# A change to a kernel

A Trainium2 kernel in raw Bass. Each change is traced through the code before it is run; then its result is given, and at the end why.

## The inputs

From the reference program:

~~~python
kernel_name = 'mk_hybrid_d1_jaxref_r4_7e269e'
~~~

The reference program's inputs, by name, type and shape:

~~~text
L0_attn_a_x: float32 [2, 2048, 256]
L0_attn_a_W_attn: float32 [256, 768]
L0_attn_a_W_proj: float32 [256, 256]
L0_attn_b_Wq: float32 [256, 256]
L0_attn_b_bq: float32 [256]
L0_attn_b_Wk: float32 [256, 256]
L0_attn_b_bk: float32 [256]
L0_attn_b_Wv: float32 [256, 256]
L0_attn_b_bv: float32 [256]
L0_attn_b_Wo: float32 [256, 256]
L0_attn_b_bo: float32 [256]
L0_attn_b_gamma: float32 [256]
L0_attn_b_beta: float32 [256]
L0_ffn_w1: float32 [1024, 256]
L0_ffn_b1: float32 [1024]
L0_ffn_w2: float32 [256, 1024]
L0_ffn_b2: float32 [256]
~~~

## The kernel

This version passes the check below. Parts that the changes do not touch are left out, as marked.

~~~python
from contextlib import ExitStack
import numpy as np
import concourse.bass as bass
from concourse import mybir
ALU = mybir.AluOpType
ACT = mybir.ActivationFunctionType
AX = mybir.AxisListType
F32 = mybir.dt.float32
F32R = mybir.dt.float32r
BF16 = mybir.dt.bfloat16
P = 128
B, T, D = 2, 2048, 256
H, HD = 16, 16
FF = 1024
KT = D // P
HT = FF // P
CH = 512
NC = T // CH
TB = CH // P
GH = 4
NG = H // GH
GROUPS = B * NG
STRIP = P // GH
SQUARE = 32
SPREAD = 2
CHUNKS = B * NC
BLOCKS = T // P
SCALE = HD ** -0.5
# ... lines 29 to 34 stand in the diff
BAND = SPAN // P + 1
DECAY_COLS = (BAND + 1) * P
PV_TIME = 400.0
LEAD = {True: 0.38, False: 0.45}
# ... lines 39 to 67 left out
def setup(nc, io, keep, dram):
    with ExitStack() as ctx:
        sb = lambda n, s, d: ctx.enter_context(nc.sbuf_tensor(n, s, d))
# ... lines 71 to 76 left out
        turned = ctx.enter_context(nc.psum_tensor("w_turned", [P, 4, CH], F32))
        sem = phase_semaphores(nc, ctx, "setup")
        w_loaded, ident_ready, zeroed = sem("w_loaded"), sem("ident_ready"), sem("zeroed")
# ... lines 80 to 85 left out
        def _(sp):
            sp.dma_start(w1[:, :, :], io["w1"].rearrange("(t p) d -> p t d", p=P)).then_inc(w_loaded, 16)
            sp.dma_start(w2[:, :, :], io["w2"].rearrange("(t p) d -> p t d", p=P)).then_inc(w_loaded, 16)
            with nc.allow_non_contiguous_dma(reason="biases as columns, once"):
                sp.dma_start(keep["b1"][:, :], columns_of(io["b1"])).then_inc(const_loaded, 16)
                sp.dma_start(keep["b2"][:, :], columns_of(io["b2"])).then_inc(const_loaded, 16)
            sp.dma_start(keep["decay"][:, :], io["decay"]).then_inc(const_loaded, 16)
            sp.wait_ge(const_loaded, 48)
            sp.wait_ge(w_kept, 4)
            sp.dma_start(dram["w1s"], w1s[:, :, :].bitcast(F32)).then_inc(signs_out, 16)
            sp.wait_ge(w_kept, 8)
            sp.dma_start(dram["w2s"], w2s[:, :, :].bitcast(F32)).then_inc(signs_out, 16)
            sp.wait_ge(signs_out, 32)
        @block.gpsimd
        def _(pool):
            pool.memset(keep["late"][:, :], 0.0).then_inc(zeroed, 1)
            pool.memset(ident[:, :], 0.0).then_inc(zeroed, 1)
            pool.memset(identr[:, :].bitcast(F32), 0.0).then_inc(zeroed, 1)
            pool.memset(keep["mask_k"][:, :].bitcast(F32), 0.0).then_inc(zeroed, 1)
            pool.memset(keep["ones_strip"][:, 0:HD], 0.0).then_inc(zeroed, 1)
            pool.memset(keep["ones_strip"][:, HD:STRIP], 1.0).then_inc(zeroed, 1)
            pool.wait_ge(zeroed, 6)
            for m in (ident, identr):
                pool.affine_select(out=m[:, :], in_=m[:, :].bitcast(F32), compare_op=ALU.not_equal, fill=1.0, base=0,
                                   pattern=[[-1, P]], channel_multiplier=1).then_inc(ident_ready, 1)
            pool.affine_select(out=keep["late"][:, CH - P:CH], in_=keep["late"][:, CH - P:CH], compare_op=ALU.is_ge,
# ... lines 112 to 117 stand in the diff
            for w, s, n, tiles, alpha in ((w1, sign1, D, HT, keep["alpha1"]), (w2, sign2, FF, KT, keep["alpha2"])):
                step = 4 * (w is w2)
                below = neg[:, :, :].rearrange("p a b -> p (a b)").rearrange("p (t d) -> p t d", t=tiles)
                dve.tensor_reduce(alpha[:, :], w[:, :, :], AX.X, ALU.add,
                                  apply_absolute_value=True).then_inc(sign_step, 1)
                dve.wait_ge(sign_step, step + 1)
                dve.tensor_scalar(alpha[:, :], alpha[:, :], 1.0 / n, None, ALU.mult).then_inc(sign_step, 1)
# ... lines 125 to 130 left out
            dve.sem_inc(signs_ready, 1)
# ... lines 132 to 142 left out
        def _(pe):
            pe.wait_ge(ident_ready, 1)
            pe.wait_ge(signs_ready, 1)
            for n in range(8):
                if n >= 4:
                    pe.wait_ge(w_kept, n - 3)
                for q in range(4):
                    if n < 4:
                        kt, half = n // 2, n % 2
                        src = sign1[:, 4 * half + q, kt * P:(kt + 1) * P]
                    else:
                        ht = 2 * (n - 4) + q // 2
                        src = sign2[:, q % 2, ht * P:(ht + 1) * P]
                    mm = pe.transpose(turned[:, n % 4, q * P:(q + 1) * P], src, ident[:, :])
                mm.then_inc(w_turned, 1)
# ... lines 158 to 168 left out
def projections(nc, name, x_dram, weights, biases, v_ones, keep, dram):
    with ExitStack() as ctx:
        sb = lambda n, s, d: ctx.enter_context(nc.sbuf_tensor(f"{name}_{n}", s, d))
        ps = lambda n, s: ctx.enter_context(nc.psum_tensor(f"{name}_{n}", s, F32))
        sm = phase_semaphores(nc, ctx, name)
        wqkv = sb("wqkv", [P, KT, 3 * D], F32)
        bqk = sb("bqk", [P, 2 * KT], F32)
        bv = sb("bv", [P, D], F32)
        x = sb("x", [P, 2, TB, D], F32)
        xn = sb("xn", [P, 2, TB, D], F32)
# ... lines 179 to 186 left out
        VW = HD + v_ones
        vt = sb("vt", [P, 2, TB, H, VW], F32)
        pt = ps("pt", [P, KT, CH])
        pqk = ps("pqk", [P, 2 * KT, CH])
        pv = ps("pv", [P, TB, D])
        w_scaled = sm("w_scaled")
        w_in, x_in, chain = sm("w_in"), [sm("x_in0"), sm("x_in1")], sm("chain")
# ... lines 194 to 200 stand in the diff
        N_W = 16 * (len(weights) + 3 * bool(biases))
        @block.sync
        def _(sp):
            def load(b, c):
# ... lines 205 to 207 left out
            for src, (a, z) in weights:
                sp.dma_start(wqkv[:, :, a:z], src.rearrange("(t p) n -> p t n", p=P)).then_inc(w_in, 16)
            if biases:
                with nc.allow_non_contiguous_dma(reason="biases as columns, once"):
                    sp.dma_start(bqk[:, 0:KT], columns_of(biases[0])).then_inc(w_in, 16)
                    sp.dma_start(bqk[:, KT:M], columns_of(biases[1])).then_inc(w_in, 16)
                sp.dma_start(bv[:, :], row_of(biases[2]).to_broadcast([P, D])).then_inc(w_in, 16)
            for par in range(2):
                sp.sem_inc(stored[par], STORE)
            def store(b, c):
                G, par = NC * b + c, c % 2
                for hl, t, ready, n in ((0, qk_hi, hi_ready, M * G + M), (1, qk_lo, lo_ready, M * G + 2 * M)):
                    sp.wait_ge(ready, n)
                    dst = dram["qk"][b, hl].rearrange("q (m a) p t -> (a p) (q m) t", a=2)
                    sp.dma_start(dst[:, :, c * CH:(c + 1) * CH], t[:, par, :, :].bitcast(F32)).then_inc(stored[par], 16)
                sp.wait_ge(v_kept, G + 2)
                sp.dma_start(dram["v"][b, c][:, 0:TB * H * VW].rearrange("p (t h e) -> p t h e", t=TB, h=H),
                             vt[:, par, :, :, :]).then_inc(stored[par], 16)
            load(0, 1)
            def body(b, last):
# ... lines 228 to 237 stand in the diff
                pool.memset(vt[:, par, :, :, HD:VW], 1.0).then_inc(vt_filled, 1)
        @block.vector
        def _(dve):
            dve.sem_inc(xn_ready, 2)
            dve.sem_inc(lo_ready, M)
            dve.sem_inc(v_kept, 1)
# ... lines 244 to 263 left out
            def finish(b, c):
                G, par = NC * b + c, c % 2
                dve.wait_ge(stored[par], STORE * (2 * b + c // 2 + 1))
                for m in range(M):
                    dve.wait_ge(hi_ready, M * G + m + 1)
# ... lines 269 to 273 left out
                for t in range(TB):
                    src = pv[:, t, :].rearrange("p (h e) -> p h e", e=HD)
# ... lines 276 to 293 left out
            if v_ones:
                dve.wait_ge(vt_filled, 2)
            sequences(dve, body)
        @block.scalar
        def _(act):
            act.sem_inc(xt_ready, 1)
# ... lines 300 to 303 left out
            def body(b, last):
                for c in range(NC):
# ... lines 306 to 311 left out
                    act.wait_ge(stored[par], STORE * (2 * b + c // 2 + 1))
                    for m in range(M):
                        act.wait_ge(qk_done, M * G + m + 1)
# ... lines 315 to 323 left out
        def _(pe):
            pe.sem_inc(turned, 2)
            pe.sem_inc(v_done, 2)
            def turn(b, c):
# ... lines 328 to 330 left out
                for t in range(TB):
                    for kt in range(KT):
                        mm = pe.transpose(pt[:, kt, t * P:(t + 1) * P], xn[:, par, t, kt * P:(kt + 1) * P],
                                          keep["ident"][:, :])
                mm.then_inc(turned, 1)
            def body(b, last):
                for c in range(NC):
                    G, par = NC * b + c, c % 2
                    pe.wait_ge(xt_ready, G + 2)
                    for m in range(M):
                        pe.wait_ge(lo_ready, M * G + m + 1)
                        for kt in range(KT):
                            mm = pe.matmul(pqk[:, m, :], wqkv[:, kt, m * P:(m + 1) * P], xt[:, par, kt, :],
                                           start=(kt == 0), stop=(kt == KT - 1))
                        mm.then_inc(qk_done, 1)
# ... lines 346 to 348 left out
                    for t in range(TB):
                        for kt in range(KT):
                            mm = pe.matmul(pv[:, t, :], xt[:, par, kt, t * P:(t + 1) * P],
                                           wqkv[:, kt, 2 * D:3 * D], start=(kt == 0), stop=(kt == KT - 1))
                    mm.then_inc(v_done, 1)
# ... lines 354 to 367 left out
def attention_plan(decayed):
# ... lines 369 to 374 left out
    for number, (g, c, kb) in enumerate(order):
# ... lines 376 to 385 left out
    for number, (g, c, kb) in enumerate(order):
# ... lines 387 to 403 left out
        for cost, item in items:
            position += cost
            timed.append((position / total - lead, number, len(timed), item))
    timed += [(g + t, 2, c, ("L", g + 1, c)) for g in range(GROUPS - 1) for c, t in enumerate(FETCH)]
    return [item for _, _, _, item in sorted(timed)]
def spaced(m, decayed):
# ... lines 410 to 412 left out
    for cost, item in m:
# ... lines 414 to 418 left out
        if item[0] == "M" and item[6] in far(item[3], decayed):
            follow((1, 0.0, ("FX", *item[1:])))
        if item[0] == "MF":
            g, c = item[1:]
            follow((3, 0.0, ("MC", g, c)))
# ... lines 424 to 436 stand in the diff
        MBANKS, EBANKS = 4, 3
        wt = sb("wt", [P, buffers, GH, CH], F32)
        wd = sb("wd", [P, 2, GH, CH], F32) if decayed else None
# ... lines 440 to 445 left out
        scol, inverse = sb("scol", [P, 2, SQUARE], F32), sb("inverse", [P, 2, SQUARE], F32)
        pm, pe_, po = ps("pm", [P, MBANKS, CH]), ps("ps", [P, EBANKS, CH]), ps("po", [P, CH])
        qk_in = [[sm(f"qk_in{i}{c}") for c in range(NC)] for i in range(2)]
        m_in = [sm(f"m_in{c}") for c in range(NC)]
        v_in = [sm("v_in0"), sm("v_in1")]
        q_padded, k_padded = ([sm(f"{n}{i}") for i in range(2)] for n in ("q_padded", "k_padded"))
        m_scores, m_reduced, m_final, m_padded = (sm(n) for n in ("m_scores", "m_reduced", "m_final", "m_padded"))
        mrow_ready = sm("mrow_ready")
        e_scores, e_weights, w_decayed = sm("e_scores"), sm("e_weights"), sm("w_decayed")
        f_done, f_diff, f_factor, f_prod, f_total = (sm(n) for n in ("f_done", "f_diff", "f_factor", "f_prod", "f_total"))
        f_padded, f_turned = sm("f_padded"), sm("f_turned")
        s_in, s_out = ([sm(f"{n}{i}") for i in range(2)] for n in ("s_in", "s_out"))
# ... lines 458 to 467 stand in the diff
        E_UNITS = GH * KBS
        FARS = [c for c in range(NC) if far(c, decayed)]
        QK_LOADS = 16 * (2 * PAIRS + 1)
# ... lines 471 to 474 left out
        Y_DMAS, S_DMAS = 16, 16 * (P // SQUARE)
        def done(g, c):
            return NC * g + c + 1
        def far_left(n):
            def is_far(k):
                per = [UNITS * (c + 1) for c in range(NC)]
                k %= M_UNITS
                for c in range(NC):
                    if k < per[c]:
                        return k % (c + 1) in far(c, decayed)
# ... lines 485 to 494 stand in the diff
                sp.sem_inc(y_out[i], Y_DMAS)
                sp.sem_inc(s_out[i], 16)
            for c in range(NC):
                sp.sem_inc(m_in[c], M_DMAS)
            def load(g, c):
                par = g % 2
# ... lines 501 to 518 stand in the diff
                kind, g = item[:2]
                if kind == "L":
                    c = item[2]
                    if g > 1 and c == 0:
                        sp.wait_ge(e_scores, E_UNITS * (g - 1))
                    if g > 1 and c == NC - 1:
                        sp.wait_ge(pv_done, KBS * (g - 1) + buffers)
                    load(g, c)
# ... lines 527 to 533 stand in the diff
                          .then_inc(m_in[c], 16)
                if kind == "O":
                    c = item[2]
                    sp.wait_ge(o_kept, done(g, c) + 1)
                    if done(g, c) > 2:
                        sp.wait_ge(s_ready, done(g, c) - 2)
                    sums = y[HD:P:STRIP, c % 2, :].rearrange("j (t k i) -> j k t i", t=TB, k=P // SQUARE)
# ... lines 541 to 543 left out
                    sp.dma_start(dram["y"][g // NG, g % NG, :, c * CH:(c + 1) * CH], y[:, c % 2, :])\
                      .then_inc(y_out[c % 2], 16)
                if kind == "SU":
                    c = item[2]
                    sp.wait_ge(s_ready, done(g, c))
# ... lines 549 to 562 stand in the diff
                    kq = n // GH
                    a, z, u = band_columns(c, kb)
                    pool.wait_ge(e_weights, E_UNITS * g + n + 1 + EBANKS)
                    pool.wait_ge(pv_done, KBS * g + kq + 1 + buffers - 2)
                    pool.tensor_tensor(wd[:, kq % 2, j, a:z], wt[:, kq % buffers, j, a:z],
                                       keep["decay"][:, u:u + z - a], ALU.mult).then_inc(w_decayed, 1)
                if item[0] == "S" and not decayed:
                    _, g, n, c, kb, j = item
                    if kb < TB * c or j < GH - 1:
                        continue
                    pool.wait_ge(e_weights, E_UNITS * g + n + 1 + EBANKS)
                    pool.sem_inc(w_turn, 1)
                    block = wt[:, n // GH % buffers, :, P * (kb - TB * c):P * (kb - TB * c + 1)]
                    pool.affine_select(out=block, in_=block, compare_op=ALU.is_ge, fill=0.0, base=0,
# ... lines 577 to 585 stand in the diff
            for item in PLAN:
                kind, g = item[:2]
                if kind == "S":
                    _, _, n, c, kb, j = item
                    a = P * max(0, kb - TB * c)
                    kq = n // GH
                    act.wait_ge(e_scores, E_UNITS * g + n + 1)
                    act.wait_ge(pv_done, KBS * g + kq + 1)
                    act.activation(wt[:, kq % buffers, j, a:CH], pe_[:, n % EBANKS, 0:CH - a], ACT.Exp)\
                       .then_inc(e_weights, 1)
                if kind == "FX":
                    _, _, n, c, qb, j, piece = item
                    act.wait_ge(m_reduced, M_UNITS * g + n + 1 + MBANKS)
                    u = TB * j + qb
                    act.activation(pm[:, n % MBANKS, :], pm[:, n % MBANKS, :], ACT.Exp,
                                   bias=mpart[:, c, piece, u:u + 1],
                                   accum_out=fsum[:, c, piece, u:u + 1]).then_inc(f_done, 1)
# ... lines 603 to 607 left out
                if kind == "O":
                    c = item[2]
                    act.wait_ge(pv_done, visits_before(g, c + 1, decayed) + buffers)
                    act.wait_ge(y_out[c % 2], Y_DMAS * (2 * g + c // 2 + 1))
                    if 2 * g + c // 2:
                        act.wait_ge(s_in[c % 2], S_DMAS * (2 * g + c // 2))
# ... lines 614 to 621 stand in the diff
            dve.wait_ge(m_padded, 2)
            if decayed:
                dve.memset(ftotal[:, :, :], 0.0).then_inc(f_padded, 1)
                dve.wait_ge(f_padded, 1)
            for item in PLAN:
                kind, g = item[:2]
                if kind == "M":
                    _, _, n, c, qb, j, piece = item
                    w = CH if piece < c else P * (qb + 1)
                    dve.wait_ge(m_scores, M_UNITS * g + n + 1)
                    u = TB * j + qb
                    if piece < c:
                        dve.tensor_reduce(mpart[:, c, piece, u:u + 1], pm[:, n % MBANKS, 0:w],
                                          AX.X, ALU.max, negate=True).then_inc(m_reduced, 1)
                    else:
                        dve.tensor_tensor_reduce(out=pm[:, n % MBANKS, 0:w], in0=pm[:, n % MBANKS, 0:w],
                                                 in1=keep["late"][:, CH - w:CH], scale=-1.0, scalar=-2 * MASK,
                                                 op0=ALU.add, op1=ALU.min,
                                                 accum_out=mpart[:, c, piece, u:u + 1]).then_inc(m_reduced, 1)
                if kind == "MF":
                    c = item[2]
                    dve.wait_ge(m_reduced, M_UNITS * g + GH * sum(TB * (a + 1) for a in range(c + 1)) + MBANKS)
# ... lines 644 to 651 left out
                if kind == "FM":
# ... lines 653 to 655 left out
                    dve.wait_ge(f_done, FAR_UNITS * g + UNITS * sum(len(far(a, decayed)) for a in range(c + 1)) + MBANKS)
# ... lines 657 to 673 left out
                if kind == "SU":
                    c = item[2]
                    dve.wait_ge(s_in[c % 2], S_DMAS * (2 * g + c // 2 + 1))
                    dve.wait_ge(s_out[c % 2], 16 * (2 * g + c // 2 + 1))
# ... lines 678 to 682 left out
                    dve.reciprocal(inverse[:, c % 2, :], scol[:, c % 2, :]).then_inc(s_ready, 1)
        @block.tensor
        def _(pe):
            pe.sem_inc(pv_done, buffers)
            for item in PLAN:
                kind, g = item[:2]
                par = g % 2
                if kind == "M":
                    _, _, n, c, qb, j, piece = item
                    if (qb, j, piece) == (0, 0, 0):
                        if g < 2:
                            pe.wait_ge(k_padded[par], c + 1)
                            pe.wait_ge(q_padded[par], c + 1)
                        pe.wait_ge(qk_in[par][c], QK_LOADS * (g // 2 + 1))
                    w = CH if piece < c else P * (qb + 1)
# ... lines 698 to 705 stand in the diff
                    if kb == near(c, decayed)[0] and j == 0:
                        pe.wait_ge(m_in[c], M_DMAS * (g + 2))
                        if c == 0:
                            pe.wait_ge(v_in[par], 16 * NC * (g // 2 + 1))
# ... lines 710 to 717 stand in the diff
                    mm.then_inc(e_scores, 1)
                if kind in ("PO", "PV"):
                    _, _, kq, c, kb = item
                    a, z, _ = band_columns(c, kb)
                    last = kb == TB * (c + 1) - 1
                    first = kb == near(c, decayed)[0]
                if kind == "PO":
                    pe.wait_ge(e_weights, E_UNITS * g + GH * (kq + 1) + EBANKS)
                    if first:
                        pe.wait_ge(o_kept, done(g, c))
                    for j in range(GH):
                        pe.matmul(po[STRIP * j:STRIP * (j + 1), a:CH], keep["ones_strip"][:, :],
                                  wt[:, kq % buffers, j, a:CH], start=first, stop=False)
                if kind == "PV" and decayed:
                    pe.wait_ge(w_decayed, E_UNITS * g + GH * (kq + 1))
                    for j in range(GH):
                        mm = pe.matmul(po[STRIP * j:STRIP * j + VW, a:z], va[:, par, kb, j, :],
                                       wd[:, kq % 2, j, a:z], start=False, stop=last)
                if kind == "PV" and not decayed:
                    pe.wait_ge(e_weights, E_UNITS * g + GH * (kq + 1) + EBANKS)
                    if first:
                        pe.wait_ge(o_kept, done(g, c))
                    if kb >= TB * c:
                        pe.wait_ge(w_masked, NC * TB * g + kb + 1)
                    for j in range(GH):
                        mm = pe.matmul(po[STRIP * j:STRIP * j + VW, a:CH], va[:, par, kb, j, :],
                                       wt[:, kq % buffers, j, a:CH], start=first, stop=last)
                if kind == "PV":
                    mm.then_inc(pv_done, 1)
# ... lines 747 to 750 left out
def dense_plan(qkv):
# ... lines 752 to 758 left out
    for G in range(CHUNKS + bool(qkv)):
# ... lines 760 to 805 left out
    else:
        plan += [("B", CHUNKS - 1), ("R", CHUNKS - 1)]
    return plan
def dense(nc, name, x_src, x_dst, w, norm, weights, biases, keep, dram):
    with ExitStack() as ctx:
        sb = lambda n, s, d: ctx.enter_context(nc.sbuf_tensor(f"{name}_{n}", s, d))
        ps = lambda n, s: ctx.enter_context(nc.psum_tensor(f"{name}_{n}", s, F32))
        sm = phase_semaphores(nc, ctx, name)
        qkv = bool(weights)
        M, GB, VW = 2 * KT, 4, HD + 1
        PLAN = dense_plan(qkv)
        ROTATION = [item for item in PLAN if item[0] in "HQ"]
        TURNS = [item for item in PLAN if item[0] in "XZ"]
        PAIRS_USED = [item for item in PLAN if item[0] in "PVB"]
        BANK = {item: k % 2 for k, item in enumerate(ROTATION)}
        BEFORE = dict(zip(ROTATION[2:], ROTATION))
        BEFORE.update(zip(TURNS[1:], TURNS))
# ... lines 823 to 830 stand in the diff
        xt_hi, xt_lo = sb("xt_hi", [P, 2, KT, CH], F32R), sb("xt_lo", [P, 2, KT, CH], F32R)
        g = sb("g", [P, GB, CH], F32)
        g_hi, g_lo = sb("g_hi", [P, GB, CH], F32R), sb("g_lo", [P, GB, CH], F32R)
# ... lines 834 to 837 left out
        if norm:
            bo, gamma, beta = (sb(n, [P, D], F32) for n in ("bo", "gamma", "beta"))
            z, zn, zg = (sb(n, [P, TB, D], F32) for n in ("z", "zn", "zg"))
            xb = sb("xb", [P, 2, TB, D], F32)
        if qkv:
            wqkv, bqk, bv = sb("wqkv", [P, KT, 3 * D], F32), sb("bqk", [P, M], F32), sb("bv", [P, D], F32)
            xn2, xt2 = sb("xn2", [P, TB, D], F32), sb("xt2", [P, KT, CH], F32)
            qk_hi, qk_lo = sb("qk_hi", [P, 2, M, CH], F32R), sb("qk_lo", [P, 2, M, CH], F32R)
            vt = sb("vt", [P, 2, TB, H, VW], F32)
        pt, ph, po, pp = ps("pt", [P, KT, CH]), ps("ph", [P, 2, CH]), ps("po", [P, KT, CH]), ps("pp", [P, TB, D])
        w_in, norm_in, signs_in = sm("w_in"), sm("norm_in"), sm("signs_in")
        qkv_in, w_scaled = sm("qkv_in"), sm("w_scaled")
        y_in, x_in = ([sm(f"{n}{i}") for i in range(2)] for n in ("y_in", "x_in"))
        yt_ready, projected, p_read = sm("yt_ready"), sm("projected"), sm("p_read")
        chain, var_ready, rs_ready, shift_ready = sm("chain"), sm("var_ready"), sm("rs_ready"), sm("shift_ready")
        power_ready, zn_ready, zg_ready, xb_ready = sm("power_ready"), sm("zn_ready"), sm("zg_ready"), sm("xb_ready")
        x1_ready, xn_ready, x_turned = sm("x1_ready"), sm("xn_ready"), sm("x_turned")
        hi_ready, lo_ready = sm("hi_ready"), sm("lo_ready")
        h_done, g_ready, g_hi_ready, g_lo_ready = sm("h_done"), sm("g_ready"), sm("g_hi_ready"), sm("g_lo_ready")
        g_used, o_kept, back, x2_ready = sm("g_used"), sm("o_kept"), sm("back"), sm("x2_ready")
        xn2_ready, x2_turned, xt2_ready = sm("xn2_ready"), sm("x2_turned"), sm("xt2_ready")
# ... lines 859 to 891 stand in the diff
                    sp.dma_start(wqkv[:, :, a:e], src.rearrange("(t p) n -> p t n", p=P)).then_inc(qkv_in, 16)
                with nc.allow_non_contiguous_dma(reason="biases as columns, once"):
                    sp.dma_start(bqk[:, 0:KT], columns_of(biases[0])).then_inc(qkv_in, 16)
                    sp.dma_start(bqk[:, KT:M], columns_of(biases[1])).then_inc(qkv_in, 16)
                sp.dma_start(bv[:, :], row_of(biases[2]).to_broadcast([P, D])).then_inc(qkv_in, 16)
            for item in PLAN:
# ... lines 898 to 909 stand in the diff
                        dst = dram["qk"][b, hl].rearrange("q (m a) p t -> (a p) (q m) t", a=2)
                        sp.dma_start(dst[:, :, c * CH:(c + 1) * CH], t[:, par, :, :].bitcast(F32)).then_inc(qk_out[par], 16)
                if item[0] == "V":
# ... lines 913 to 918 stand in the diff
                    sp.wait_ge(qk_out[par], STORE * (CHUNKS // 2))
        @block.gpsimd
        def _(pool):
            pool.memset(power[:, :], -0.5).then_inc(power_ready, 1)
# ... lines 923 to 928 stand in the diff
                nonlocal norms
                n = norms
                norms += 1
# ... lines 932 to 934 left out
                pool.tensor_tensor(shift[:, n % 2, :], mean[:, n % 2, :], rs[:, n % 2, :], ALU.mult).then_inc(shift_ready, 1)
                pool.wait_ge(shift_ready, n + 1)
                return n % 2
            def normalise(dst, src, n):
                for t in range(TB):
                    s = pool.tensor_scalar(dst[:, t, :], src[:, t, :], rs[:, n, t:t + 1], shift[:, n, t:t + 1],
                                           ALU.mult, ALU.add)
# ... lines 942 to 944 left out
            for item in PLAN:
                G = item[1]
                if item[0] == "P" and norm:
# ... lines 948 to 950 left out
                    pool.tensor_tensor(xb[:, G % 2, :, :], x[:, G % 2, :, :],
                                       beta[:, :].unsqueeze(1).to_broadcast([P, TB, D]), ALU.add).then_inc(xb_ready, 1)
                if item[0] == "S" and norm:
# ... lines 954 to 958 left out
                    pool.tensor_tensor(zg[:, :, :], zn[:, :, :], gamma[:, :].unsqueeze(1).to_broadcast([P, TB, D]),
                                       ALU.mult).then_inc(zg_ready, 1)
# ... lines 961 to 971 left out
        def _(pe):
            def wait_bank(item):
                if item in BEFORE:
# ... lines 975 to 977 left out
                    else:
                        pe.wait_ge(qk_hi_ready, M * G + n + 1)
                        pe.wait_ge(qk_lo_ready, M * G + n + 1)
# ... lines 981 to 988 left out
            def wait_pair(item):
                if item in BEFORE:
                    what, G = BEFORE[item]
                    pe.wait_ge({"P": p_read, "V": v_kept, "B": x2_ready}[what], G + 1)
            def turn(src, turned):
                for t in range(TB):
                    for kt in range(KT):
                        mm = pe.transpose(pt[:, kt, t * P:(t + 1) * P], src[:, t, kt * P:(kt + 1) * P],
                                          keep["ident"][:, :])
                mm.then_inc(turned, 1)
            for item in PLAN:
                G = item[1]
                par = G % 2
                if item[0] == "P":
                    if G == 0:
                        pe.wait_ge(w_in, N_W)
                    pe.wait_ge(yt_ready, G + 1)
                    wait_pair(item)
                    for t in range(TB):
                        for kt in range(KT):
                            mm = pe.matmul(pp[:, t, :], yt[:, kt, t * P:(t + 1) * P], wp[:, kt, :],
                                           start=(kt == 0), stop=(kt == KT - 1))
                    mm.then_inc(projected, 1)
# ... lines 1012 to 1015 left out
                if item[0] == "H":
# ... lines 1017 to 1024 left out
                    for kt in range(KT):
                        for part in (xt_hi, xt_lo):
                            mm = pe.matmul(ph[:, BANK[item], :], w1s[:, kt, h * P:(h + 1) * P], part[:, par, kt, :],
                                           start=(n == 0), stop=(n == 2 * KT - 1))
                            n += 1
                    mm.then_inc(h_done, 1)
                if item[0] == "O":
# ... lines 1032 to 1035 left out
                    for part in (g_hi, g_lo):
                        for kt in range(KT):
                            mm = pe.matmul(po[:, kt, :], w2s[:, h, kt * P:(kt + 1) * P], part[:, h % GB, :],
                                           start=(h == 0 and part is g_hi), stop=(h == HT - 1 and part is g_lo))
                    mm.then_inc(g_used, 1)
                if item[0] == "B":
                    pe.wait_ge(o_kept, G + 1)
                    wait_pair(item)
                    for t in range(TB):
                        for kt in range(KT):
                            mm = pe.transpose(pp[:, t, kt * P:(kt + 1) * P], o[:, kt, t * P:(t + 1) * P],
                                              keep["ident"][:, :])
                    mm.then_inc(back, 1)
# ... lines 1049 to 1052 left out
                if item[0] == "Q":
# ... lines 1054 to 1059 left out
                    for kt in range(KT):
                        mm = pe.matmul(ph[:, BANK[item], :], wqkv[:, kt, m * P:(m + 1) * P], xt2[:, kt, :],
                                       start=(kt == 0), stop=(kt == KT - 1))
                    mm.then_inc(qk_done, 1)
                if item[0] == "V":
                    wait_pair(item)
                    for t in range(TB):
                        for kt in range(KT):
                            mm = pe.matmul(pp[:, t, :], xt2[:, kt, t * P:(t + 1) * P], wqkv[:, kt, 2 * D:3 * D],
                                           start=(kt == 0), stop=(kt == KT - 1))
                    mm.then_inc(v_done, 1)
        @block.scalar
        def _(act):
            act.dma_start(wp[:, :, :], w.rearrange("(t p) n -> p t n", p=P)).then_inc(w_in, 16)
            act.dma_start(x[:, 0, :, :], at(x_src, 0, 0)).then_inc(x_in[0], 16)
            act.dma_start(w1s[:, :, :].bitcast(F32), dram["w1s"]).then_inc(signs_in, 16)
            act.dma_start(w2s[:, :, :].bitcast(F32), dram["w2s"]).then_inc(signs_in, 16)
            for item in PLAN:
# ... lines 1078 to 1084 left out
                if item[0] == "H":
# ... lines 1086 to 1090 left out
                    act.activation(g[:, h % GB, :], ph[:, BANK[item], :], ACT.Gelu, bias=keep["b1"][:, h:h + 1],
                                   scale=keep["alpha1"][:, h:h + 1]).then_inc(g_ready, 1)
# ... lines 1093 to 1105 left out
                if item[0] == "Q":
                    m = item[2]
                    act.wait_ge(qk_done, M * G + m + 1)
                    if G >= 2:
                        act.wait_ge(qk_out[par], STORE * (G // 2))
# ... lines 1111 to 1113 left out
        def _(dve):
            steps = norms = 0
            def moments(src):
# ... lines 1117 to 1128 left out
                dve.tensor_scalar(mean[:, n, :], mean[:, n, :], -0.5, None, ALU.mult)
                dve.tensor_tensor(half[:, 0, :], half[:, 0, :], half[:, 0, :], ALU.mult)
                dve.tensor_scalar(half[:, 1, :], half[:, 1, :], 1.0 / D, EPS, ALU.mult, ALU.add).then_inc(chain, 1)
# ... lines 1132 to 1135 left out
            for item in PLAN:
                G = item[1]
                par = G % 2
                if item == ("X", 1) and qkv:
                    dve.wait_ge(qkv_in, N_QKV)
                    dve.tensor_scalar(bqk[:, 0:KT], bqk[:, 0:KT], SCALE, None, ALU.mult)
                    dve.tensor_scalar(wqkv[:, :, 0:D], wqkv[:, :, 0:D], SCALE, None, ALU.mult).then_inc(w_scaled, 1)
                    dve.wait_ge(w_scaled, 1)
                    dve.wait_ge(vt_filled, 2)
                if item[0] == "Y":
# ... lines 1146 to 1152 stand in the diff
                        if G:
                            dve.wait_ge(zn_ready, G)
                        else:
                            dve.wait_ge(norm_in, N_NORM)
                        dve.tensor_tensor(z[:, :, :], pp[:, :, :], bo[:, :].unsqueeze(1).to_broadcast([P, TB, D]),
# ... lines 1158 to 1189 left out
                if item[0] == "R":
                    dve.wait_ge(back, G + 1)
                    if G >= 2:
                        dve.wait_ge(stored[par], 16 * (G // 2))
# ... lines 1194 to 1199 left out
                if item[0] == "Q":
                    m = item[2]
                    dve.wait_ge(qk_hi_ready, M * G + m + 1)
# ... lines 1203 to 1214 left out
def build(nc, t, decay, out):
    def chunks(a):
        return a.rearrange("b (c t p) d -> b c p t d", t=TB, p=P)
    with ExitStack() as ctx:
        def dram(n, shape, dt):
            return nc.dram_tensor(n, shape, dt, kind="Internal").ap()
        def sb(n, shape, dt):
            return ctx.enter_context(nc.sbuf_tensor(n, shape, dt))
        x = [chunks(t["L0_attn_a_x"])] + [chunks(dram("x1", (B, T, D), F32))] + [chunks(out)]
        scratch = {
            "qk": dram("qk", (B, 2, 2, NG, GH * HD, T), F32),
            "v": dram("v", (B, NC, P, TB * H * (HD + 1)), F32),
            "y": dram("y", (B, NG, P, T), F32),
            "inverse": dram("inverse", (B, NC, H, CH), F32),
            "w1s": dram("w1s", (P, KT, FF), F32), "w2s": dram("w2s", (P, HT, D), F32),
        }
        keep = {
            "ident": sb("ident", [P, P], F32), "identr": sb("identr", [P, P], F32R),
            "mask_k": sb("mask_k", [P, P], F32R),
            "ones_strip": sb("ones_strip", [P, STRIP], F32),
            "late": sb("late", [P, CH], F32),
# ... lines 1236 to 1241 stand in the diff
        projections(nc, "qkv_a", x[0], [(t["L0_attn_a_W_attn"], (0, 3 * D))], None, False, keep, scratch)
        attention(nc, "att_a", True, keep, scratch)
        dense(nc, "mid", x[0], x[1], t["L0_attn_a_W_proj"], None,
              [(t[f"L0_attn_b_W{n}"], (i * D, (i + 1) * D)) for i, n in enumerate("qkv")],
              [t[f"L0_attn_b_b{n}"] for n in "qkv"], keep, scratch)
        attention(nc, "att_b", False, keep, scratch)
        dense(nc, "end", x[1], x[2], t["L0_attn_b_Wo"], [t[f"L0_attn_b_{n}"] for n in ("bo", "gamma", "beta")],
              None, None, keep, scratch)
def kernel(**inputs):
# ... lines 1251 to 1257 left out
    out = nc.dram_tensor("out", (B, T, D), F32, kind="ExternalOutput").ap()
# ... lines 1259 to 1261 left out
~~~

## The check

Each version is built for the chip and then run in the instruction-level simulator with its race detector on. The run must end, and the outputs must be finite and agree with the reference within bounds. A version can fail by a data race, a semaphore race, a deadlock, NaN or inf, wrong values, a read of memory that it has not written, or a refusal by the build. The simulator fills memory that was never written with NaN and refuses most reads of bytes that still belong to an earlier tile.

## Change 1, to the kernel above

~~~diff
--- before.py
+++ after.py
@@ -29,6 +29,8 @@
 EPS = 1e-5
 MASK = -1e37
 PAIRS = 4
+FIRST_LOADS = 16 * 2 * PAIRS
+Y_LOADS = 16 * 2 * KT
 MROW = PAIRS * HD
 ECHOIC, DECAY_LENGTH = 16, 512
 SPAN = DECAY_LENGTH - 1
@@ -112,6 +114,10 @@
                                fill=MASK, base=0, pattern=[[-1, P]], channel_multiplier=1).then_inc(ident_ready, 1)
             pool.affine_select(out=keep["mask_k"][:, :], in_=keep["mask_k"][:, :].bitcast(F32), compare_op=ALU.is_ge,
                                fill=MASK, base=0, pattern=[[1, P]], channel_multiplier=-1).then_inc(ident_ready, 1)
+            pool.wait_ge(ident_ready, 4)
+            pool.memset(keep["k_first"][MROW:P, :, :].bitcast(F32), 1.0).then_inc(zeroed, 1)
+            pool.memset(keep["q_first"][MROW:P, :, :].bitcast(F32), 0.0).then_inc(zeroed, 1)
+            pool.wait_ge(zeroed, 8)
         @block.vector
         def _(dve):
             dve.wait_ge(w_loaded, 32)
@@ -194,7 +200,7 @@
         var_ready, sd_ready, xn_ready = sm("var_ready"), sm("sd_ready"), sm("xn_ready")
         turned, xt_ready, qk_done, v_done = sm("turned"), sm("xt_ready"), sm("qk_done"), sm("v_done")
         hi_ready, lo_ready, v_kept, vt_filled = sm("hi_ready"), sm("lo_ready"), sm("v_kept"), sm("vt_filled")
-        stored = [sm(f"stored{i}") for i in range(2)]
+        stored, first_in = [sm(f"stored{i}") for i in range(2)], sm("first_in")
         block = ctx.enter_context(nc.Block())
         M = 2 * KT
         STORE = 16 * 3
@@ -228,10 +234,14 @@
                 for c in range(NC):
                     if not last or c + 2 < NC:
                         load(b, c + 2)
+                    if last and c == NC - 1:
+                        sp.wait_ge(stored[0], STORE * (B * NC // 2))
+                        load_first_chunk(sp, keep, dram, first_in)
                     store(b, c)
             sequences(sp, body)
             for par in range(2):
                 sp.wait_ge(stored[par], STORE * (B * NC // 2 + 1))
+            sp.wait_ge(first_in, FIRST_LOADS)
         @block.gpsimd
         def _(pool):
             for par in range(2 if v_ones else 0):
@@ -424,13 +434,29 @@
             if far(c, decayed):
                 follow((8, 0.0, ("FE", g, c)), (11, 0.0, ("FM", g, c)), (14, 0.0, ("FT", g, c)))
     return out + [(200.0, x[2]) for x in sorted(late, key=lambda x: x[0])]
+def group_of(dram, g):
+    return dram["qk"].rearrange("b h q g (j d) t -> b g h q d j t", d=HD)[g // NG, g % NG]
+def load_first_chunk(eng, keep, dram, loaded):
+    src = group_of(dram, 0)
+    for r in range(PAIRS):
+        rows = slice(r * HD, (r + 1) * HD)
+        eng.dma_start(keep["k_first"][rows, :, :].bitcast(F32), src[r % 2, 1, :, :, 0:CH]).then_inc(loaded, 16)
+        eng.dma_start(keep["q_first"][rows, :, :].bitcast(F32), src[r // 2, 0, :, :, 0:CH]).then_inc(loaded, 16)
+def load_y(eng, y, inverse, dram, b, c, loaded):
+    rows = dram["y"][b].rearrange("g (j s) t -> (g j) s t", s=STRIP)
+    for k in range(KT):
+        heads = slice(k * H // KT, (k + 1) * H // KT)
+        eng.dma_start(y[:, k, :], rows[heads, 0:HD, c * CH:(c + 1) * CH]).then_inc(loaded, 16)
+        eng.dma_start(inverse[:, k, :], dram["inverse"][b, c, heads, :].unsqueeze(1).to_broadcast([H // KT, HD, CH]))\
+           .then_inc(loaded, 16)
 def attention(nc, name, decayed, keep, dram):
     with ExitStack() as ctx:
         sb = lambda n, s, d: ctx.enter_context(nc.sbuf_tensor(f"{name}_{n}", s, d))
         ps = lambda n, s: ctx.enter_context(nc.psum_tensor(f"{name}_{n}", s, F32))
         sm = phase_semaphores(nc, ctx, name)
-        kop = sb("kop", [P, 2, GH, T], F32R)
-        qop = sb("qop", [P, 2, NC, GH, CH], F32R)
+        others = [(par, c) for par in range(2) for c in range(NC)][1:]
+        kop = {(0, 0): keep["k_first"], **{x: sb(f"kop{x[0]}{x[1]}", [P, GH, CH], F32R) for x in others}}
+        qop = {(0, 0): keep["q_first"], **{x: sb(f"qop{x[0]}{x[1]}", [P, GH, CH], F32R) for x in others}}
         VW = HD if decayed else HD + 1
         va = sb("va", [P, 2, BLOCKS, GH, VW], F32)
         buffers = 4
@@ -458,10 +484,9 @@
         s_summed, s_ready = sm("s_summed"), sm("s_ready")
         w_masked, w_turn = sm("w_masked"), sm("w_turn")
         pv_done, o_kept = sm("pv_done"), sm("o_kept")
-        y_out = [sm(f"y_out{i}") for i in range(2)]
+        y_out, first_in = [sm(f"y_out{i}") for i in range(2)], sm("first_in")
         block = ctx.enter_context(nc.Block())
-        qk_g = dram["qk"].rearrange("b h q g (j d) t -> b g h q d j t", d=HD)
-        qk_g = [qk_g[g // NG, g % NG] for g in range(GROUPS)]
+        qk_g = [group_of(dram, g) for g in range(GROUPS)]
         v_g = [[dram["v"][g // NG, c][:, 0:TB * H * VW].rearrange("p (t g e) -> g p t e", t=TB, g=NG)[g % NG]
                 .rearrange("p t (j e) -> p t j e", j=GH) for c in range(NC)] for g in range(GROUPS)]
         KBS = sum(len(near(c, decayed)) for c in range(NC))
@@ -485,10 +510,9 @@
                     k -= per[c]
             k = n - MBANKS
             return sum(is_far(i) for i in range(k + 1)) if k >= 0 else -sum(is_far(i) for i in range(k + 1, 0))
-        def pad(eng, t, par, padded):
-            for c in range(NC):
-                part = t[MROW:P, par, :, c * CH:(c + 1) * CH] if t is kop else t[MROW:P, par, c, :, :]
-                eng.memset(part.bitcast(F32), 1.0 if t is kop else 0.0).then_inc(padded, 1)
+        def pad(eng, t, par, chunks, padded):
+            for c in chunks:
+                eng.memset(t[par, c][MROW:P, :, :].bitcast(F32), 1.0 if t is kop else 0.0).then_inc(padded, 1)
         @block.sync
         def _(sp):
             for i in range(2):
@@ -501,18 +525,19 @@
                 cols = slice(c * CH, (c + 1) * CH)
                 for r in range(PAIRS):
                     rows = slice(r * HD, (r + 1) * HD)
-                    sp.dma_start(kop[rows, par, :, cols].bitcast(F32), qk_g[g][r % 2, 1, :, :, cols]).then_inc(qk_in[par][c], 16)
+                    sp.dma_start(kop[par, c][rows, :, :].bitcast(F32), qk_g[g][r % 2, 1, :, :, cols]).then_inc(qk_in[par][c], 16)
                     if g:
-                        sp.dma_start(qop[rows, par, c, :, :].bitcast(F32), qk_g[g][r // 2, 0, :, :, cols])\
+                        sp.dma_start(qop[par, c][rows, :, :].bitcast(F32), qk_g[g][r // 2, 0, :, :, cols])\
                           .then_inc(qk_in[par][c], 16)
                 if g < 2:
                     sp.sem_inc(qk_in[par][c], 16)
                 else:
-                    sp.dma_start(qop[MROW:MROW + 1, par, c, :, :].bitcast(F32),
-                                 qop[96:97, par, c, :, :].bitcast(F32)).then_inc(qk_in[par][c], 16)
+                    sp.dma_start(qop[par, c][MROW:MROW + 1, :, :].bitcast(F32),
+                                 qop[par, c][96:97, :, :].bitcast(F32)).then_inc(qk_in[par][c], 16)
                 for a in range(NC) if c == NC - 1 else ():
                     sp.dma_start(va[:, par, TB * a:TB * (a + 1), :, :], v_g[g][a]).then_inc(v_in[par], 16)
-            for c in range(NC):
+            sp.sem_inc(qk_in[0][0], QK_LOADS)
+            for c in range(1, NC):
                 load(0, c)
             sp.wait_ge(m_padded, 2)
             for item in PLAN:
@@ -527,7 +552,7 @@
                 if kind == "MC":
                     c = item[2]
                     sp.wait_ge(mrow_ready, MADE[g, c])
-                    row = qop[MROW:MROW + 1, g % 2, c, :, :].bitcast(F32)
+                    row = qop[g % 2, c][MROW:MROW + 1, :, :].bitcast(F32)
                     row = row.rearrange("o j (t k i) -> o (j t) k i", t=TB, k=P // SQUARE)
                     for k in range(P // SQUARE):
                         sp.dma_start(row[:, :, k, :], mrow[SQUARE * k:SQUARE * (k + 1):SPREAD, c, :].bitcast(F32))\
@@ -549,14 +574,21 @@
                     rows = dram["inverse"][g // NG, c, GH * (g % NG):GH * (g % NG) + GH, :]
                     sp.dma_start(rows.rearrange("j (t k i) -> k (j t) i", t=TB, k=P // SQUARE),
                                  inverse[0:P:SPREAD, c % 2, :]).then_inc(s_out[c % 2], 16)
+                if item == ("SU", GROUPS - 1, 0):
+                    sp.wait_ge(y_out[0], Y_DMAS * (NG * NC // 2 + 1))
+                    sp.wait_ge(s_out[0], 16 * (NG * NC // 2 + 1))
+                    load_y(sp, keep["y_first"], keep["inverse_first"], dram, 0, 0, first_in)
+            sp.wait_ge(first_in, Y_LOADS)
             for i in range(2):
                 sp.wait_ge(y_out[i], Y_DMAS * (GROUPS * NC // 2 + 1))
                 sp.wait_ge(s_out[i], 16 * (GROUPS * NC // 2 + 1))
         @block.gpsimd
         def _(pool):
-            for t, par, padded in ((kop, 0, k_padded), (qop, 1, q_padded), (kop, 1, k_padded)):
-                pad(pool, t, par, padded[par])
-            pool.wait_ge(k_padded[1], NC)
+            pool.sem_inc(k_padded[0], 1)
+            pad(pool, kop, 0, range(1, NC), k_padded[0])
+            pad(pool, kop, 1, range(NC), k_padded[1])
+            pad(pool, qop, 1, range(NC), q_padded[1])
+            pool.wait_ge(q_padded[1], NC)
             for item in PLAN:
                 if item[0] == "S" and decayed:
                     _, g, n, c, kb, j = item
@@ -577,9 +609,9 @@
                                        pattern=[[0, GH], [1, P]], channel_multiplier=-1).then_inc(w_masked, 1)
         @block.scalar
         def _(act):
-            for c in range(NC):
+            for c in range(1, NC):
                 for r in range(PAIRS):
-                    act.dma_start(qop[r * HD:(r + 1) * HD, 0, c, :, :].bitcast(F32),
+                    act.dma_start(qop[0, c][r * HD:(r + 1) * HD, :, :].bitcast(F32),
                                   qk_g[0][r // 2, 0, :, :, c * CH:(c + 1) * CH]).then_inc(qk_in[0][c], 16)
             act.sem_inc(e_weights, EBANKS)
             act.sem_inc(f_done, MBANKS)
@@ -614,8 +646,9 @@
                     act.activation(y[:, c % 2, :], po[:, :], ACT.Copy).then_inc(o_kept, 1)
         @block.vector
         def _(dve):
-            pad(dve, qop, 0, q_padded[0])
             dve.sem_inc(m_reduced, MBANKS)
+            dve.sem_inc(q_padded[0], 1)
+            pad(dve, qop, 0, range(1, NC), q_padded[0])
             dve.memset(po[:, :], 0.0).then_inc(o_kept, 1)
             dve.memset(mneg[:, :, :].bitcast(F32), 0.0).then_inc(m_padded, 1)
             dve.memset(scol[:, :, :], 1.0).then_inc(m_padded, 1)
@@ -698,8 +731,8 @@
                     pe.wait_ge(m_reduced, M_UNITS * g + max(n + 1, MBANKS))
                     if FARS:
                         pe.wait_ge(f_done, FAR_UNITS * g + far_left(n) + MBANKS)
-                    mm = pe.matmul(pm[:, n % MBANKS, 0:w], qop[:, par, c, j, qb * P:(qb + 1) * P],
-                                   kop[:, par, j, piece * CH:piece * CH + w], start=True, stop=True)
+                    mm = pe.matmul(pm[:, n % MBANKS, 0:w], qop[par, c][:, j, qb * P:(qb + 1) * P],
+                                   kop[par, piece][:, j, 0:w], start=True, stop=True)
                     mm.then_inc(m_scores, 1)
                 if kind == "S":
                     _, _, n, c, kb, j = item
@@ -710,8 +743,8 @@
                     a = P * max(0, kb - TB * c)
                     pe.wait_ge(e_weights, E_UNITS * g + max(n + 1, EBANKS))
                     diagonal = decayed and kb >= TB * c
-                    mm = pe.matmul(pe_[:, n % EBANKS, 0:CH - a], kop[:, par, j, kb * P:(kb + 1) * P],
-                                   qop[:, par, c, j, a:CH], start=True, stop=not diagonal)
+                    mm = pe.matmul(pe_[:, n % EBANKS, 0:CH - a], kop[par, kb // TB][:, j, kb % TB * P:(kb % TB + 1) * P],
+                                   qop[par, c][:, j, a:CH], start=True, stop=not diagonal)
                     if diagonal:
                         mm = pe.matmul(pe_[:, n % EBANKS, 0:P], keep["identr"][:, :], keep["mask_k"][:, :],
                                        start=False, stop=True)
@@ -823,8 +856,8 @@
         BEFORE.update(zip(PAIRS_USED[1:], PAIRS_USED))
         wp = sb("wp", [P, KT, D], F32)
         w1s, w2s = sb("w1_signs", [P, KT, FF], F32R), sb("w2_signs", [P, HT, D], F32R)
-        y, x = sb("y", [P, 2, KT, CH], F32), sb("x", [P, 2, TB, D], F32)
-        inverse = sb("inverse", [P, 2, KT, CH], F32)
+        y, inverse = ([keep[f"{n}_first"], sb(f"{n}_second", [P, KT, CH], F32)] for n in ("y", "inverse"))
+        x = sb("x", [P, 2, TB, D], F32)
         yt = sb("yt", [P, KT, CH], F32)
         x1, x2 = sb("x1", [P, 3, TB, D], F32), sb("x2", [P, 2, TB, D], F32)
         xn = sb("xn", [P, TB, D], F32)
@@ -859,33 +892,26 @@
         qk_done, qk_hi_ready, qk_lo_ready = sm("qk_done"), sm("qk_hi_ready"), sm("qk_lo_ready")
         v_done, v_kept, vt_filled = sm("v_done"), sm("v_kept"), sm("vt_filled")
         stored, qk_out = [sm(f"stored{i}") for i in range(2)], [sm(f"qk_out{i}") for i in range(2)]
+        first_in = sm("first_in")
         block = ctx.enter_context(nc.Block())
         N_W, N_NORM = 16, 16 * 3
-        Y_LOADS = 16 * 2 * KT
         N_QKV = 16 * (len(weights) + 3) if qkv else 0
         STORE = 16 * 3
         @block.sync
         def _(sp):
-            def load_y(G):
-                b, c, cols = G // NC, G % NC, slice(G % NC * CH, G % NC * CH + CH)
+            def load_y_of(G):
                 if G >= 2:
                     sp.wait_ge(yt_ready, G - 1)
-                rows = dram["y"][b].rearrange("g (j s) t -> (g j) s t", s=STRIP)
-                for k in range(KT):
-                    heads = slice(k * H // KT, (k + 1) * H // KT)
-                    sp.dma_start(y[:, G % 2, k, :], rows[heads, 0:HD, cols]).then_inc(y_in[G % 2], 16)
-                    sp.dma_start(inverse[:, G % 2, k, :],
-                                 dram["inverse"][b, c, heads, :].unsqueeze(1).to_broadcast([H // KT, HD, CH]))\
-                      .then_inc(y_in[G % 2], 16)
+                load_y(sp, y[G % 2], inverse[G % 2], dram, G // NC, G % NC, y_in[G % 2])
             def load_x(G):
                 if G >= 2:
                     sp.wait_ge(xb_ready if norm else p_read, G - 1)
                 sp.dma_start(x[:, G % 2, :, :], at(x_src, 0, G)).then_inc(x_in[G % 2], 16)
-            load_y(0)
+            sp.sem_inc(y_in[0], Y_LOADS)
             if norm:
                 for t, src in zip((bo, gamma, beta), norm):
                     sp.dma_start(t[:, :], row_of(src).to_broadcast([P, D])).then_inc(norm_in, 16)
-            load_y(1)
+            load_y_of(1)
             load_x(1)
             if qkv:
                 for src, (a, e) in weights:
@@ -898,12 +924,15 @@
                 G = item[1]
                 b, c, par = G // NC, G % NC, G % 2
                 if item[0] == "Y" and G + 2 < CHUNKS:
-                    load_y(G + 2)
+                    load_y_of(G + 2)
                 if item[0] == "P" and G + 2 < CHUNKS:
                     load_x(G + 2)
                 if item[0] == "R":
                     sp.wait_ge(x2_ready, G + 1)
                     sp.dma_start(x_dst[b, c], x2[:, par, :, :]).then_inc(stored[par], 16)
+                if item == ("Q", CHUNKS - 1, M - 1):
+                    sp.wait_ge(qk_out[0], STORE)
+                    load_first_chunk(sp, keep, dram, first_in)
                 if item == ("Q", G, M - 1):
                     for hl, t, ready in ((0, qk_hi, qk_hi_ready), (1, qk_lo, qk_lo_ready)):
                         sp.wait_ge(ready, M * (G + 1))
@@ -913,6 +942,8 @@
                     sp.wait_ge(v_kept, G + 1)
                     sp.dma_start(dram["v"][b, c].rearrange("p (t h e) -> p t h e", t=TB, h=H), vt[:, par, :, :, :])\
                       .then_inc(qk_out[par], 16)
+            if qkv:
+                sp.wait_ge(first_in, FIRST_LOADS)
             for par in range(2):
                 sp.wait_ge(stored[par], 16 * (CHUNKS // 2))
                 if qkv:
@@ -923,6 +954,10 @@
             if qkv:
                 for par in range(2):
                     pool.memset(vt[:, par, :, :, HD:VW], 1.0).then_inc(vt_filled, 1)
+                pool.wait_ge(power_ready, 1)
+                pool.wait_ge(vt_filled, 2)
+                pool.memset(keep["q_first"][MROW:P, :, :].bitcast(F32), 0.0).then_inc(vt_filled, 1)
+                pool.wait_ge(vt_filled, 3)
             pool.wait_ge(power_ready, 1)
             norms = 0
             def scales():
@@ -1146,7 +1181,7 @@
                     dve.wait_ge(y_in[par], Y_LOADS * (G // 2 + 1))
                     if G:
                         dve.wait_ge(projected, G)
-                    dve.tensor_tensor(yt[:, :, :], y[:, par, :, :], inverse[:, par, :, :], ALU.mult).then_inc(yt_ready, 1)
+                    dve.tensor_tensor(yt[:, :, :], y[par][:, :, :], inverse[par][:, :, :], ALU.mult).then_inc(yt_ready, 1)
                 if item[0] == "P":
                     dve.wait_ge(projected, G + 1)
                     if norm:
@@ -1236,6 +1271,8 @@
             "decay": sb("decay", [P, DECAY_COLS], F32),
             "alpha1": sb("alpha1", [P, HT], F32), "alpha2": sb("alpha2", [P, KT], F32),
             "b1": sb("b1", [P, HT], F32), "b2": sb("b2", [P, KT], F32),
+            "k_first": sb("k_first", [P, GH, CH], F32R), "q_first": sb("q_first", [P, GH, CH], F32R),
+            "y_first": sb("y_first", [P, KT, CH], F32), "inverse_first": sb("inverse_first", [P, KT, CH], F32),
         }
         ffn = {"w1": t["L0_ffn_w1"], "b1": t["L0_ffn_b1"], "w2": t["L0_ffn_w2"], "b2": t["L0_ffn_b2"], "decay": decay}
         setup(nc, ffn, keep, scratch)
~~~

### Trace

1. Hunks in order.
- Constants `FIRST_LOADS` = 16·2·4 = 128 and `Y_LOADS` = 16·2·2 = 64.
- `setup`: Pool memsets rows 64 to 127 of `k_first` and `q_first`; `zeroed` rises to 8.
- `projections`: new `first_in`, and `load_first_chunk` before the last store.
- New helpers `group_of`, `load_first_chunk` and `load_y`.
- `attention`: `kop` and `qop` become dicts of [P, GH, CH] tiles, with (0,0) in `keep`. Pads, loads, MC rows and both matmuls are reindexed. `load_y` is added at `("SU", 7, 0)`.
- `dense`: `y` and `inverse` become lists, `y_in[0]` is pre-incremented, `load_first_chunk` runs at the last Q, and `q_first` is re-padded.
- `keep` gains four tiles.

2. Setup pads. Pool waits `ident_ready` 4, which its four affine_selects reach, so no Pool write is outstanding. Two memsets take `zeroed` from 6 to 8 and Pool waits 8. The start partition is 64, the same form as the old `t[MROW:P, ...]`. The operands are legal.

3. In `projections`, does `sp.wait_ge(stored[0], STORE * (B * NC // 2))` really prove that chunk (0,0) is in DRAM? `stored[0]` starts at 48. Even stores (0,0), (0,2), (1,0), (1,2) add 48 each, and the wait is for 192 = 48 + 3·48. Could increments of the fourth store stand in for an earlier one? Store (1,2) is issued after `hi_ready` for G=6, and ScalarE produced that only after `wait_ge(stored[0], 48*(2+1+1))` = 192. So 192 means exactly the first three stores, and (0,0) has landed.

4. The eight DMAs read hi/lo, q/k, group 0, columns 0:512, the slices that the old loads took, and write rows 0 to 63. `sp.wait_ge(first_in, FIRST_LOADS)` needs 128 = 8·16, the full count, which is what the Trainium skill's DMA page requires for landed data. The next phase therefore starts with data present.

5. Counts of `qk_in[0][c]` in attention. For c=0, `sp.sem_inc(qk_in[0][0], QK_LOADS)` gives 16·9 = 144; `load` is skipped and ScalarE's loop starts at 1. For c=1..3: four k DMAs, one `sem_inc` of 16 and four ScalarE DMAs give 144. g=1 gives 64+64+16 = 144. g=2, c=0 gives 9 DMAs, reaching 288, and PE waits `QK_LOADS * (2 // 2 + 1)` = 288. V loads still happen because range(1, NC) reaches c=3. No wait is short or met early.

6. Pads in attention. PE waits `k_padded[0]` at c+1. Pool's `sem_inc` gives 1, then memsets for c=1,2,3 give 2,3,4 in order. `q_padded[0]` does the same on VectorE. For par 1, each semaphore gets four memset increments. Pool's closing wait moved to `q_padded[1]`, now the last memset. The dict test `t is kop` still chooses 1.0 or 0.0, since the dict itself is passed.

7. Reindexed matmuls. Previously k columns were `piece*CH : piece*CH+w`; now tile (par, piece), 0:w. For kb=13: tile 3, columns 128 to 255, formerly 1664 to 1791, which is 3·512+128. The values are identical. The MC row keeps shape [1, GH, CH].

8. Does stale content survive in `q_first` into the second attention? Row 64 holds the max row of g=6 after `att_a`. In `mid`, Pool memsets rows 64 to 127 to 0.0 and waits `vt_filled` 3. VectorE's `wait_ge(vt_filled, 2)` is still reached by the vt memsets alone, because the third increment comes after Pool's wait for 2. `k_first` rows 64 and up are never overwritten, since k DMAs stop at row 63, so the ones persist. Row 96 stays zero for the g≥2 copy.

9. `mid` loading the first chunk: `wait_ge(qk_out[0], 48)` at ("Q", 7, 3). G=0 contributes exactly 3·16. G=2's q/k stores follow ScalarE's wait `STORE * (G // 2)` = 48, so 48 cannot be a mix. Group 0 of batch 0, chunk 0 is written by G=0. The end wait of 128 covers the loads.

10. `load_y` in attention at ("SU", 7, 0). `y_out[0]`: 16 at start plus two even chunks for each of groups 0 to 3, 8·16, gives 144 = 16·(16//2+1). ScalarE waits `y_out` before reusing each y slot, so one is in flight and 144 names the batch-0 writes. `s_out[0]` is likewise 144, serialised by VectorE's wait. The source is batch 0, c=0, all 16 heads. The four DMAs give 64, and the `first_in` wait is for 64.

11. Dense consumption. `sp.sem_inc(y_in[0], Y_LOADS)` gives 64 for G=0. G=2's load waits `yt_ready` 1, then brings 128 for the wait of 64·2. The write into `y_first` therefore follows its reader. `y[par][:, :, :]` has the old shape. `load_y_of` calls the module function, and no local name shadows it.

12. Space, `att_a`, bytes per partition.
- Old `keep`: 512·3 + 128 + 2048 + 2560 + 80 = 6352.
- New `keep` tiles: 8192·2 + 4096·2 = 24576.
- Fourteen k/q tiles: 114688.
- `va` 8192, `wt` 32768, `wd` 16384.
- `scol` and `inverse`: 512.

The sum is 203472. The output tile `y` at [P, 2, CH] adds 4096, for 207568, leaving about 5,300 under about 208 KiB. Lines 440 to 445 hold the small tiles; `mpart`, `fsum`, `mrow` and `mneg` suggest about 3 KiB more, and the far-factor tiles are also unseen. The net growth here is 8192, from `y_first` and `inverse_first`. The total cannot be formed and stays a real risk of a refused build.

13. Space in `mid`: the printed tiles come to about 161 KB, and with `keep` at 30928 about 192 KB. Lines 834 to 837 would have to exceed 20 KB to overflow. The second attention has no `wd`, so it is 16 KiB lighter. Only `att_a` is close.

14. PE and PSUM are untouched in bank use. Added waits on SP refer to counts already reached or independently driven, so no cycle appears.

15. Weighing: orderings, counts and values all close on printed lines. The riskiest new access is the DRAM read in `load_first_chunk` inside `projections`, closed by the wait at 192 together with ScalarE's wait before chunk (1,2). The remaining doubt is the SBUF total of `att_a`, whose small tiles are not printed. The forecast is a pass, with refusal by the build as the main alternative.

Verdict before the run: it passes the check (chance of passing: 74 in 100).

### Result

The version passed the check.

## Why change 1 passed

A near version failed with a data race:

~~~text
RaceCondition: Serialization hazard (Pool instruction with Q7 core 4 writing SBUF partitions 64-79 then Pool instruction with Q7 core 0 writing SBUF partitions 64-79): the earlier instruction is Pool instruction #8 and engine Pool is only synchronized with Pool instructions through #4 when the current instruction issues; two Q7 cores both reading, or both writing, the same 16 SBUF partitions at the same time can corrupt data and hang the Pool engine (seen on trn2 hardware). Make the Pool engine wait for the earlier instruction's completion before it issues the current one.
Earlier instruction:
[cut]
~~~

From that version to this one:

~~~diff
--- before.py
+++ after.py
@@ -105,6 +105,4 @@
             pool.memset(identr[:, :].bitcast(F32), 0.0).then_inc(zeroed, 1)
             pool.memset(keep["mask_k"][:, :].bitcast(F32), 0.0).then_inc(zeroed, 1)
-            pool.memset(keep["k_first"][MROW:P, :, :].bitcast(F32), 1.0)
-            pool.memset(keep["q_first"][MROW:P, :, :].bitcast(F32), 0.0)
             pool.memset(keep["ones_strip"][:, 0:HD], 0.0).then_inc(zeroed, 1)
             pool.memset(keep["ones_strip"][:, HD:STRIP], 1.0).then_inc(zeroed, 1)
@@ -117,4 +115,8 @@
             pool.affine_select(out=keep["mask_k"][:, :], in_=keep["mask_k"][:, :].bitcast(F32), compare_op=ALU.is_ge,
                                fill=MASK, base=0, pattern=[[1, P]], channel_multiplier=-1).then_inc(ident_ready, 1)
+            pool.wait_ge(ident_ready, 4)
+            pool.memset(keep["k_first"][MROW:P, :, :].bitcast(F32), 1.0).then_inc(zeroed, 1)
+            pool.memset(keep["q_first"][MROW:P, :, :].bitcast(F32), 0.0).then_inc(zeroed, 1)
+            pool.wait_ge(zeroed, 8)
         @block.vector
         def _(dve):
@@ -953,5 +955,8 @@
                 for par in range(2):
                     pool.memset(vt[:, par, :, :, HD:VW], 1.0).then_inc(vt_filled, 1)
-                pool.memset(keep["q_first"][MROW:P, :, :].bitcast(F32), 0.0)
+                pool.wait_ge(power_ready, 1)
+                pool.wait_ge(vt_filled, 2)
+                pool.memset(keep["q_first"][MROW:P, :, :].bitcast(F32), 0.0).then_inc(vt_filled, 1)
+                pool.wait_ge(vt_filled, 3)
             pool.wait_ge(power_ready, 1)
             norms = 0
~~~

The riskiest spot is where Pool switches start partition. A memset from partition 0 writes partitions 64-79 with core 4; one starting at `MROW` = 64 writes them with core 0, since cores count from the operand's start. The message gives the rule: two Q7 cores writing the same 16 partitions need a completion wait between the instructions. The Trainium skill's GPSIMD page likewise says consecutive Pool instructions are no barrier between cores.

The near version put the unsignalled `k_first` memset directly after the full-height `mask_k` memset, before `pool.wait_ge(zeroed, 6)`. That is likely the reported pair, #8 then its successor; the message does not name the buffers. Its memset of `q_first` in `dense` directly after the `vt` memsets has the same form; that site alone was not run.

Here `pool.wait_ge(zeroed, 6)` and `pool.wait_ge(ident_ready, 4)` finish all partition-0 work first, and `pool.wait_ge(zeroed, 8)` closes the far side. In `dense`, waits on `power_ready` 1 and `vt_filled` 2 precede the memset and `vt_filled` 3 follows. The attention pads all start at 64, so the same cores serve them in order, and the last one's `pool.wait_ge(q_padded[1], NC)` precedes the main loop.

On a chip. No chip run of this version is shown, and a pass in the simulator leaves that open.

The trace in hindsight. The forecast was right. Step 2 decided most of it: "Pool waits `ident_ready` 4, which its four affine_selects reach, so no Pool write is outstanding". It never stated why an outstanding write to another buffer would matter; the core mapping from start 64 is absent. Step 8 used the `vt_filled` order only for VectorE's count, and step 15 ranked a DRAM read riskiest. Step 13 is false: "16 KiB lighter"; `va` grows from 8192 to 8704 bytes there, so the printed tiles are 15872 bytes lighter. The other counts recompute, 144, 192 and 203472 among them. Steps 12 and 13 leaned on left-out tiles; the build settles that space doubt. Step 12's "about 3 KiB more" was a guess.

To carry over. When a change adds a Pool compute instruction at a new start partition, check that completion waits or an explicit drain separate it from Pool instructions before and after that reach the same partitions through other cores, both reading or both writing, even when the buffers differ.
